# A change to a kernel

A Trainium2 kernel in Tile. Each change is traced through the code before it is run; then its result is given, and at the end why.

## The inputs

From the reference program:

~~~python
kernel_name = 'mk_perceiver_d1_seqx_r2_7e8c6c'
~~~

The reference program's inputs, by name, type and shape:

~~~text
x: float32 [4, 128, 1024]
ctx_2048: float32 [4, 2048, 1024]
L0_xattn_Wq: float32 [1024, 1024]
L0_xattn_bq: float32 [1024]
L0_xattn_Wkv: float32 [1024, 2048]
L0_xattn_bkv: float32 [2048]
L0_xattn_Wp: float32 [1024, 1024]
L0_xattn_bp: float32 [1024]
L0_attn_Wq: float32 [1024, 1024]
L0_attn_bq: float32 [1024]
L0_attn_Wk: float32 [1024, 1024]
L0_attn_bk: float32 [1024]
L0_attn_Wv: float32 [1024, 1024]
L0_attn_bv: float32 [1024]
L0_attn_Wo: float32 [1024, 1024]
L0_attn_bo: float32 [1024]
L0_ffn_gate_up_packed: int32 [5632, 128]
L0_ffn_gate_up_scales: float16 [8, 5632]
L0_ffn_down_packed: int32 [1024, 352]
L0_ffn_down_scales: float16 [22, 1024]
~~~

## The kernel

This version passes the check below.

~~~python
import math
from contextlib import ExitStack
import numpy as np
import concourse.bass as bass
import concourse.tile as tile
from concourse import bass_isa, mybir
from concourse._compat import with_exitstack
from concourse.bass import ts
from concourse.masks import make_causal_mask, make_identity
F32 = mybir.dt.float32
BF16 = mybir.dt.bfloat16
F16 = mybir.dt.float16
I32 = mybir.dt.int32
I16 = mybir.dt.int16
F32R = mybir.dt.float32r
AF = mybir.ActivationFunctionType
ALU = mybir.AluOpType
AX = mybir.AxisListType
PSUM = bass.MemoryType.PSUM
DRAM = bass.MemoryType.DRAM
P = 128
B, S, C = 4, 128, 1024
NT = B * S // P
NC = C // P
H, D = 16, 64
NP = H // 2
NK = 4 * 2048
KB = NK // 512
KT = NK // P
KC = 2048
NKC = NK // KC
INNER = 2816
WORDS = INNER // 8
WT = [(0, 128), (128, 128), (256, 96)]
ROUND = 12582912.0
LOWEST = -3.0e38
F16_UNITS = 16777216.0
UP = 4096.0
FP4_UP = 16384.0
FP4_BITS = 0x8E000000 - (1 << 32)
@with_exitstack
def tile_perceiver(
    ctx: ExitStack,
    tc: tile.TileContext,
    x,
    ctxT,
    xWq,
    xbq,
    xWkv,
    xbkv,
    xWp,
    xbp,
    aWq,
    abq,
    aWk,
    abk,
    aWv,
    abv,
    aWo,
    abo,
    gu_packed,
    gu_scales,
    dn_packed,
    dn_scales,
    rope,
    out,
):
    nc = tc.nc
    const = ctx.enter_context(tc.tile_pool(name="const", bufs=1))
    dram = ctx.enter_context(tc.tile_pool(name="dram", bufs=1, space=DRAM))
    ident = const.tile([P, P], F32, name="ident")
    make_identity(nc, ident)
    ident_b = const.tile([P, P], BF16, name="ident_b")
    make_identity(nc, ident_b)
    ident_h = const.tile([P, P], F16, name="ident_h")
    make_identity(nc, ident_h)
    k_d = dram.tile([NP, P, NK], BF16, name="k_d")
    v_d = dram.tile([NK, C], F32, name="v_d")
    sk_d = dram.tile([H, NK], F32, name="sk_d")
    def load_weight(pool, w, n, name, bufs=None):
        t = pool.tile([P, NC, n], F32, name=name, tag="weight", bufs=bufs)
        src = w.rearrange("(k p) n -> p k n", p=P)
        for k in range(NC):
            nc.sync.dma_start(out=t[:, k, :], in_=src[:, k, :])
        return t
    def load_row(pool, row, n, name):
        t = pool.tile([P, n], F32, name=name)
        nc.sync.dma_start(out=t, in_=row.partition_broadcast(P))
        return t
    def transpose_into(psum, dst, src, columns, scale=1.0):
        for g in range(2):
            pt = psum.tile([P, 4, P], F32, name="pt", tag="pt", bufs=2)
            for i in range(4):
                nc.tensor.transpose(pt[:, i, :], columns(src, 4 * g + i), ident)
            nc.scalar.mul(dst[:, 4 * g : 4 * g + 4, :], pt, scale)
    def chunk(src, k):
        return src[:, ts(k, P)]
    def layernorm(pool, xt, xn):
        st = pool.tile([P, 2, nc.vector.BN_STATS_DIM], F32, name="ln_st", tag="ln_st", bufs=2)
        for i in range(2):
            nc.vector.bn_stats(st[:, i, :], xt[:, ts(i, 512)])
        mv = pool.tile([P, 2], F32, name="ln_mv", tag="ln_mv", bufs=2)
        nc.vector.bn_aggr(mv, st)
        rstd = pool.tile([P, 1], F32, name="ln_rstd", tag="ln_rstd", bufs=2)
        nc.vector.tensor_scalar_add(rstd, mv[:, 1:2], 1e-5)
        nc.scalar.activation(rstd, rstd, AF.Sqrt)
        nc.vector.reciprocal(rstd, rstd)
        nc.vector.tensor_scalar(xn, xt, mv[:, 0:1], rstd, ALU.subtract, ALU.mult)
    def matmul_chunks(ps, lhs, rhs):
        for k in range(NC):
            nc.tensor.matmul(ps, lhsT=lhs(k), rhs=rhs(k), start=(k == 0), stop=(k == NC - 1))
    def split(src, hi, lo, df):
        nc.scalar.mul(hi, src, 1.0 - 0.5 / UP)
        nc.vector.tensor_tensor(lo, src, hi, ALU.subtract)
        nc.vector.scalar_tensor_tensor(df, lo, -1.0 - UP, src, ALU.mult, ALU.add)
    def matmul_halves(a, b, lhs, rhs):
        for k in range(NC):
            for i, ps in enumerate((a, a, b)):
                nc.tensor.matmul(
                    ps,
                    lhsT=lhs(i, k),
                    rhs=rhs(i, k),
                    start=(k == 0 and i != 1),
                    stop=(k == NC - 1 and i != 0),
                )
    def heads(t):
        return t.rearrange("p (h d) -> p h d", d=D)
    def quantise(pool, val, n, s_out, out_b, pre=1.0):
        am = pool.tile([P, n], F32, name="am", tag="am", bufs=2)
        nc.vector.tensor_reduce(am, heads(val), AX.X, ALU.max, apply_absolute_value=True)
        if pre != 1.0:
            nc.vector.tensor_scalar_mul(am, am, pre)
        nc.vector.tensor_scalar(s_out, am, 1.0 / 127.0, 1e-8, ALU.mult, ALU.max)
        rs = pool.tile([P, n], F32, name="rs", tag="rs", bufs=2)
        nc.vector.reciprocal(rs, s_out)
        if pre != 1.0:
            nc.vector.tensor_scalar_mul(rs, rs, pre)
        sc = pool.tile([P, n * D], F32, name="qsc", tag="qsc", bufs=1)
        nc.vector.tensor_tensor(
            heads(sc), heads(val), rs.unsqueeze(2).to_broadcast([P, n, D]), ALU.mult
        )
        nc.vector.tensor_scalar(out_b, sc, ROUND, ROUND, ALU.add, ALU.subtract)
    xq = ExitStack()
    qpool = xq.enter_context(tc.tile_pool(name="qpool", bufs=1))
    qT = qpool.tile([P, NP, NT * P], BF16, name="qT")
    sq = qpool.tile([P, NT, H], F32, name="sq")
    nsq = qpool.tile([P, NT, H], F32, name="nsq")
    sv = qpool.tile([P, C], F32, name="sv")
    rsv = qpool.tile([P, C], F32, name="rsv")
    kvstack = ExitStack()
    kv_w = kvstack.enter_context(tc.tile_pool(name="kv_w", bufs=1))
    sk = kv_w.tile([P, H, KT], F32, name="sk")
    vmax = kv_w.tile([P, C], F32, name="vmax")
    nc.vector.memset(vmax, 0.0)
    w_src = xWkv.rearrange("(k p) n -> p k n", p=P)
    def load_halves(i):
        w3 = []
        for k in range(NC):
            raw = kv_w.tile([P, C], F32, name="w_raw", tag="w_raw", bufs=2)
            nc.sync.dma_start(out=raw, in_=w_src[:, k, ts(i, C)])
            parts = [
                kv_w.tile([P, C], F32R, name=f"w_{n}", tag=f"w_{n}", bufs=NC + 1) for n in "hld"
            ]
            split(raw, *parts)
            nc.vector.tensor_scalar_mul(parts[1], parts[1], UP)
            w3.append(parts)
        bias = kv_w.tile([P, C], F32, name="bkv", tag="bkv")
        nc.sync.dma_start(out=bias, in_=xbkv[ts(i, C)].partition_broadcast(P))
        return w3, bias
    with tc.tile_pool(name="q_w", bufs=1) as q_w, tc.tile_pool(
        name="q_ps", bufs=2, space=PSUM
    ) as q_ps:
        xts = []
        for t in range(NT):
            xt = q_w.tile([P, C], F32, name=f"xt{t}", tag="xt", bufs=2)
            nc.sync.dma_start(out=xt, in_=x[ts(t, P), :])
            xts.append(xt)
        wq_src = xWq.rearrange("(k p) n -> p k n", p=P)
        wqs = {}
        for n in range(2):
            for k in range(NC):
                wqs[n, k] = q_w.tile([P, 512], F32, name=f"wq{n}_{k}", tag="wq", bufs=NC + 1)
                nc.sync.dma_start(out=wqs[n, k], in_=wq_src[:, k, ts(n, 512)])
        bq = load_row(q_w, xbq, C, "bq")
        halves = load_halves(0)
        xnTs = []
        for t in range(NT):
            xn = q_w.tile([P, C], F32, name=f"xn{t}", tag="xn", bufs=1)
            layernorm(q_w, xts[t], xn)
            xnT = q_w.tile([P, NC, P], F32, name=f"xnT{t}")
            transpose_into(q_ps, xnT, xn, chunk)
            xnTs.append(xnT)
        for n in range(2):
            for t in range(NT):
                ps = q_ps.tile([P, 512], F32, name="q_ps_t", tag="ps")
                matmul_chunks(ps, lambda k: xnTs[t][:, k, :], lambda k: wqs[n, k])
                qf = q_w.tile([P, 512], F32, name="qf", tag="qf", bufs=2)
                nc.vector.tensor_tensor(qf, ps, bq[:, ts(n, 512)], ALU.add)
                qi = q_w.tile([P, 512], BF16, name="qi", tag="qi", bufs=2)
                quantise(q_w, qf, 8, sq[:, t, ts(n, 8)], qi, pre=1.0 / math.sqrt(D))
                pt = q_ps.tile([P, 4, P], BF16, name="q_pt", tag="ptb")
                for p in range(4):
                    nc.tensor.transpose(pt[:, p, :], qi[:, ts(p, P)], ident_b)
                nc.scalar.copy(qT[:, ts(n, 4), ts(t, P)], pt)
        nc.vector.tensor_scalar_mul(nsq, sq, -1.0)
    kv_c = kvstack.enter_context(tc.tile_pool(name="kv_c", bufs=2))
    kv_t = kvstack.enter_context(tc.tile_pool(name="kv_t", bufs=2))
    kv_ps = kvstack.enter_context(tc.tile_pool(name="kv_ps", bufs=6, space=PSUM))
    tokens = {}
    def load_tokens(s):
        if s < 2 * KT:
            raw = kv_c.tile([P, NC, P], F32, name="c_raw", tag="c_raw")
            nc.sync.dma_start(out=raw, in_=ctxT[s % KT])
            c3 = [kv_c.tile([P, NC, P], F32R, name=f"c_{n}", tag=f"c_{n}") for n in "hld"]
            split(raw, *c3)
            tokens[s] = c3
    def project_tile(s, halves):
        w3, bias = halves
        load_tokens(s + 1)
        c3 = tokens.pop(s)
        f = kv_t.tile([P, C], F32, name="f", tag="f", bufs=3)
        for n in range(2):
            cols = ts(n, 512)
            a = kv_ps.tile([P, 512], F32, name="kv_a", tag="ps")
            b = kv_ps.tile([P, 512], F32, name="kv_b", tag="ps")
            matmul_halves(a, b, lambda i, k: c3[i][:, k, :], lambda i, k: w3[k][i][:, cols])
            fa = kv_t.tile([P, 512], F32, name="fa", tag="fa")
            nc.scalar.mul(fa, a, 1.0 + 1.0 / UP)
            nc.vector.scalar_tensor_tensor(f[:, cols], b, -1.0 / UP, fa, ALU.mult, ALU.add)
        nc.vector.tensor_tensor(f, f, bias, ALU.add)
        return f
    load_tokens(0)
    for tt in range(KT):
        f = project_tile(tt, halves)
        if tt % 2 == 0:
            kst = kv_t.tile([P, NP, 256], BF16, name="kst", tag="kst", bufs=1)
        ki = kv_t.tile([P, C], BF16, name="ki", tag="ki")
        quantise(kv_t, f, H, sk[:, :, tt], ki)
        pt = kv_ps.tile([P, NP, P], BF16, name="kv_pt", tag="ptb", bufs=2)
        for p in range(NP):
            nc.tensor.transpose(pt[:, p, :], ki[:, ts(p, P)], ident_b)
        nc.scalar.copy(kst[:, :, ts(tt % 2, P)], pt)
        if tt % 2 == 1:
            nc.gpsimd.dma_start(
                out=k_d[:, :, ts(tt // 2, 256)].rearrange("h p n -> p h n"), in_=kst
            )
    halves = load_halves(1)
    sk_rows = sk_d.rearrange("(g j) (t n) -> g (j t) n", j=2, n=P)
    for p in range(NP):
        pt = kv_ps.tile([P, P], F32, name="sk_pt", tag="ps")
        nc.tensor.transpose(pt, sk[:, 2 * p : 2 * p + 2, :], ident)
        row = kv_t.tile([P, P], F32, name="sk_row", tag="sk_row")
        nc.scalar.copy(row, pt)
        nc.gpsimd.dma_start(out=sk_rows[p], in_=row)
    for tt in range(KT):
        f = project_tile(KT + tt, halves)
        va = kv_t.tile([P, C], F32, name="va", tag="qsc", bufs=1)
        nc.scalar.activation(va, f, AF.Abs)
        nc.vector.tensor_tensor(vmax, vmax, va, ALU.max)
        nc.gpsimd.dma_start(out=v_d[ts(tt, P), :], in_=f)
    vall = kv_t.tile([P, C], F32, name="vall", tag="qsc", bufs=1)
    nc.gpsimd.partition_all_reduce(vall, vmax, P, bass_isa.ReduceOp.max)
    nc.vector.tensor_scalar(sv, vall, 1.0 / 127.0, 1e-8, ALU.mult, ALU.max)
    nc.vector.reciprocal(rsv, sv)
    kvstack.close()
    opool_s = ExitStack()
    opool = opool_s.enter_context(tc.tile_pool(name="opool", bufs=1))
    xo = opool.tile([P, NT, C], F32, name="xo")
    with tc.tile_pool(name="at", bufs=2) as at, tc.tile_pool(
        name="at_s", bufs=4
    ) as small, tc.tile_pool(name="sc_ps", bufs=2, space=PSUM) as sc_ps, tc.tile_pool(
        name="at_ps", bufs=2, space=PSUM
    ) as at_ps:
        kts, vqs, sks = {}, {}, {}
        def load_pair(p, c):
            kt = at.tile([P, KC], BF16, name=f"kt{p}_{c}", tag="kt", bufs=6)
            nc.sync.dma_start(out=kt, in_=k_d[p, :, ts(c, KC)])
            vq = at.tile([P, KC // P, P], F16, name=f"vq{p}_{c}", tag="vq", bufs=6)
            for g in range(2):
                vf = at.tile([P, 8, P], F32, name=f"vl{p}_{c}_{g}", tag="vl", bufs=2)
                nc.sync.dma_start(
                    out=vf,
                    in_=v_d[ts(2 * c + g, 8 * P), ts(p, P)].rearrange("(t n) d -> n t d", n=P),
                )
                nc.vector.tensor_tensor(
                    vf, vf, rsv[:, ts(p, P)].unsqueeze(1).to_broadcast([P, 8, P]), ALU.mult
                )
                nc.vector.tensor_scalar(
                    vq[:, ts(g, 8), :], vf, ROUND, ROUND, ALU.add, ALU.subtract
                )
            kts[p, c], vqs[p, c] = kt, vq
        def load_scales(h, c):
            t = at.tile([P, KC], F32, name=f"sk{h}_{c}", tag="sk", bufs=5)
            nc.sync.dma_start(out=t, in_=sk_d[h, ts(c, KC)].partition_broadcast(P))
            sks[h, c] = t
        units = [(h, t) for h in range(H) for t in range(NT)]
        state = {}
        def scores(u, c):
            h, t = u
            p, j = divmod(h, 2)
            if t == 0:
                if j == 0:
                    load_pair(p, c)
                load_scales(h, c)
            rows = slice(D * j, D * j + D)
            if c == 0:
                mx = small.tile([P, 2 * NKC], F32, name="mx", tag="mx")
                state[u] = {"mx": mx, "e": [], "a": []}
            e = at.tile([P, KC], F32, name="e", tag="e", bufs=6)
            for g in range(2):
                ps = sc_ps.tile([P, 1024], F32, name="sc", tag="sc")
                for i in range(2):
                    nc.tensor.matmul(
                        ps[:, ts(i, 512)],
                        lhsT=qT[rows, p, ts(t, P)],
                        rhs=kts[p, c][rows, ts(2 * g + i, 512)],
                        start=True,
                        stop=True,
                    )
                nc.vector.tensor_tensor_reduce(
                    out=e[:, ts(g, 1024)],
                    in0=ps,
                    in1=sks[h, c][:, ts(g, 1024)],
                    scale=1.0,
                    scalar=LOWEST,
                    op0=ALU.mult,
                    op1=ALU.max,
                    accum_out=state[u]["mx"][:, 2 * c + g : 2 * c + g + 1],
                )
            state[u]["e"].append(e)
        def exponentials(u):
            h, t = u
            st = state[u]
            m = small.tile([P, 1], F32, name="m", tag="m")
            nc.vector.tensor_reduce(m, st["mx"], AX.X, ALU.max)
            nc.vector.tensor_scalar(
                m, m, nsq[:, t, h : h + 1], math.log(255.0), ALU.mult, ALU.add
            )
            st["sum"] = small.tile([P, NKC], F32, name="sum", tag="sum")
            for c in range(NKC):
                a = at.tile([P, KC], I16, name="a", tag="a", bufs=5)
                st["a"].append(a)
                nc.scalar.activation(
                    a,
                    st["e"][c],
                    AF.Exp,
                    bias=m,
                    scale=sq[:, t, h : h + 1],
                    accum_out=st["sum"][:, c : c + 1],
                )
        def values(u, c):
            h, t = u
            p, j = divmod(h, 2)
            st = state[u]
            if c == 0:
                st["av"] = at_ps.tile([P, D], F32, name="av", tag="av")
            a = st["a"][c].bitcast(F16)
            aT = at.tile([P, KC // P, P], F16, name="aT", tag="aT")
            for g in range(2):
                pt = at_ps.tile([P, 8, P], F16, name="a_pt", tag="a_pt")
                for i in range(8):
                    nc.tensor.transpose(pt[:, i, :], a[:, ts(8 * g + i, P)], ident_h)
                copy = nc.scalar.copy if g else nc.vector.tensor_copy
                copy(aT[:, ts(g, 8), :], pt)
            n = KC // P
            for i in range(n):
                nc.tensor.matmul(
                    st["av"],
                    lhsT=aT[:, i, :],
                    rhs=vqs[p, c][:, i, ts(j, D)],
                    start=(c == 0 and i == 0),
                    stop=(c == NKC - 1 and i == n - 1),
                )
            if c == NKC - 1:
                r = small.tile([P, 1], F32, name="r", tag="r")
                nc.vector.tensor_reduce(r, st["sum"], AX.X, ALU.add)
                nc.vector.reciprocal(r, r)
                nc.vector.tensor_scalar_mul(r, r, F16_UNITS)
                nc.vector.scalar_tensor_tensor(
                    xo[:, t, ts(h, D)], st["av"], r, sv[:, ts(h, D)], ALU.mult, ALU.mult
                )
                del state[u]
        for n in range(len(units) + 1):
            for c in range(NKC):
                if n < len(units):
                    scores(units[n], c)
                if n > 0:
                    values(units[n - 1], c)
            if n < len(units):
                exponentials(units[n])
    xpool = ctx.enter_context(tc.tile_pool(name="xpool", bufs=1, side="right"))
    x1 = xpool.tile([P, NT, C], F32, name="x1")
    def project(pool, psum, src, w, b, res, dst):
        for t in range(NT):
            sT = pool.tile([P, NC, P], F32, name="sT", tag="sT", bufs=2)
            transpose_into(psum, sT, src(t), chunk)
            for n in range(2):
                ps = psum.tile([P, 512], F32, name="pj_ps", tag="ps", bufs=2)
                matmul_chunks(ps, lambda k: sT[:, k, :], lambda k: w[:, k, ts(n, 512)])
                o = dst(t)[:, ts(n, 512)]
                nc.vector.tensor_tensor(o, ps, res(t)[:, ts(n, 512)], ALU.add)
                nc.vector.tensor_tensor(o, o, b[:, ts(n, 512)], ALU.add)
    with tc.tile_pool(name="xp", bufs=1) as xp, tc.tile_pool(
        name="xp_ps", bufs=2, space=PSUM
    ) as xp_ps:
        wp = load_weight(xp, xWp, C, "wp")
        bp = load_row(xp, xbp, C, "bp")
        xr = xp.tile([P, NT, C], F32, name="xr")
        nc.sync.dma_start(out=xr, in_=x.rearrange("(t p) c -> p t c", p=P))
        project(
            xp, xp_ps, lambda t: xo[:, t, :], wp, bp, lambda t: xr[:, t, :], lambda t: x1[:, t, :]
        )
    opool_s.close()
    xq.close()
    with tc.tile_pool(name="sa", bufs=1) as sa, tc.tile_pool(
        name="sa_t", bufs=2
    ) as sa_t, tc.tile_pool(name="sa_ps", bufs=2, space=PSUM) as sa_ps:
        ws = [
            load_weight(sa, w, C, name, bufs=3) for w, name in ((aWq, "awq"), (aWk, "awk"), (aWv, "awv"))
        ]
        bs = [load_row(sa, b, C, name) for b, name in ((abq, "abq_b"), (abk, "abk_b"), (abv, "abv_b"))]
        bo = load_row(sa, abo, C, "abo_b")
        cs = sa.tile([P, 2, D], F32, name="cs")
        nc.sync.dma_start(out=cs, in_=rope.rearrange("i p d -> p i d"))
        mask = sa.tile([P, P], F32, name="mask")
        make_causal_mask(nc, mask, -1e30)
        ao = sa.tile([P, NT, C], F32, name="ao")
        for t in range(NT):
            xn = sa_t.tile([P, C], F32, name="xn", tag="xn")
            layernorm(sa_t, x1[:, t, :], xn)
            xnT = sa_t.tile([P, NC, P], F32, name="xnT", tag="xnT")
            transpose_into(sa_ps, xnT, xn, chunk)
            qkv = []
            for i in range(3):
                f = sa_t.tile([P, C], F32, name=f"f{i}", tag=f"f{i}", bufs=1)
                for n in range(2):
                    ps = sa_ps.tile([P, 512], F32, name="sa_ps_t", tag="ps")
                    matmul_chunks(ps, lambda k: xnT[:, k, :], lambda k: ws[i][:, k, ts(n, 512)])
                    nc.vector.tensor_tensor(f[:, ts(n, 512)], ps, bs[i][:, ts(n, 512)], ALU.add)
                qkv.append(f)
            qkT = []
            for i in range(2):
                f = qkv[i]
                rot = sa_t.tile([P, C], F32, name="rot", tag="rot", bufs=1)
                f2 = f.rearrange("p (h d two) -> p h d two", d=D // 2, two=2)
                r2 = rot.rearrange("p (h d two) -> p h d two", d=D // 2, two=2)
                sin2 = cs[:, 1, :].rearrange("p (d two) -> p d two", two=2)
                for e in range(2):
                    nc.vector.tensor_tensor(
                        r2[:, :, :, e],
                        f2[:, :, :, 1 - e],
                        sin2[:, :, e].unsqueeze(1).to_broadcast([P, H, D // 2]),
                        ALU.mult,
                    )
                nc.vector.tensor_tensor(
                    heads(f), heads(f), cs[:, 0, :].unsqueeze(1).to_broadcast([P, H, D]), ALU.mult
                )
                nc.vector.tensor_tensor(f, f, rot, ALU.add)
                fT = sa_t.tile([P, NC, P], F32, name=f"fT{i}", tag=f"fT{i}", bufs=1)
                transpose_into(sa_ps, fT, f, chunk)
                qkT.append(fT)
            sc = sa_t.tile([P, H, P], F32, name="sc", tag="sc", bufs=1)
            sc_gij = sc.rearrange("p (g i j) n -> p g i j n", i=4, j=2)
            for g in range(2):
                for j in range(2):
                    ps = sa_ps.tile([P, 4, P], F32, name="sa_sc", tag="ps")
                    rows = slice(D * j, D * j + D)
                    for i in range(4):
                        nc.tensor.matmul(
                            ps[:, i, :],
                            lhsT=qkT[0][rows, 4 * g + i, :],
                            rhs=qkT[1][rows, 4 * g + i, :],
                            start=True,
                            stop=True,
                        )
                    nc.vector.tensor_tensor(
                        sc_gij[:, g, :, j, :],
                        ps,
                        mask.unsqueeze(1).to_broadcast([P, 4, P]),
                        ALU.add,
                    )
            mx = sa_t.tile([P, H], F32, name="sa_mx", tag="sa_mx")
            nc.vector.tensor_reduce(mx, sc, AX.X, ALU.max)
            nc.vector.tensor_scalar_mul(mx, mx, -1.0 / math.sqrt(D))
            sm = sa_t.tile([P, H], F32, name="sa_sm", tag="sa_sm")
            for h in range(H):
                nc.scalar.activation(
                    sc[:, h, :],
                    sc[:, h, :],
                    AF.Exp,
                    bias=mx[:, h : h + 1],
                    scale=1.0 / math.sqrt(D),
                    accum_out=sm[:, h : h + 1],
                )
            nc.vector.reciprocal(sm, sm)
            for g in range(2):
                aT = sa_t.tile([P, 8, P], F32, name="sa_aT", tag="sa_aT", bufs=1)
                for q in range(2):
                    pt = sa_ps.tile([P, 4, P], F32, name="sa_pt", tag="pt")
                    for i in range(4):
                        nc.tensor.transpose(pt[:, i, :], sc[:, 8 * g + 4 * q + i, :], ident)
                    nc.scalar.copy(aT[:, ts(q, 4), :], pt)
                po = sa_ps.tile([P, 8, D], F32, name="sa_po", tag="po")
                for i in range(8):
                    nc.tensor.matmul(
                        po[:, i, :],
                        lhsT=aT[:, i, :],
                        rhs=qkv[2][:, ts(8 * g + i, D)],
                        start=True,
                        stop=True,
                    )
                nc.vector.tensor_tensor(
                    heads(ao[:, t, ts(g, 512)]),
                    po,
                    sm[:, ts(g, 8)].unsqueeze(2).to_broadcast([P, 8, D]),
                    ALU.mult,
                )
        wo = load_weight(sa, aWo, C, "awo", bufs=3)
        project(
            sa_t, sa_ps, lambda t: ao[:, t, :], wo, bo, lambda t: x1[:, t, :], lambda t: x1[:, t, :]
        )
    with tc.tile_pool(name="ff", bufs=1) as ff, tc.tile_pool(name="ff_t", bufs=2) as ff_t:
        gs = ff.tile([P, 2 * INNER], F16, name="gs")
        for g in range(8):
            nc.sync.dma_start(out=gs[ts(g, 16), :], in_=gu_scales[g, :].partition_broadcast(16))
        ds = ff.tile([P, len(WT), C], F16, name="ds")
        for i, (_, n) in enumerate(WT):
            for g in range(n // 16):
                nc.sync.dma_start(
                    out=ds[ts(g, 16), i, :], in_=dn_scales[8 * i + g, :].partition_broadcast(16)
                )
        xT = ff.tile([P, NC, NT * P], F32, name="xT")
        hT = ff.tile([P, 8 * len(WT), NT * P], F32, name="hT")
        y = ff.tile([P, NT, C], F32, name="y")
        with tc.tile_pool(name="fl_ps", bufs=2, space=PSUM) as fl_ps:
            for t in range(NT):
                xn = ff_t.tile([P, C], F32, name="xn", tag="xn")
                layernorm(ff_t, x1[:, t, :], xn)
                x8 = xn.rearrange("p (w n) -> p w n", n=8)
                transpose_into(fl_ps, xT[:, :, ts(t, P)], x8, lambda s, k: s[:, :, k], FP4_UP)
        def dequantise(words, scales, rows, n):
            bits = ff_t.tile([P, 8, 512], I32, name="bits", tag="bits", bufs=1)
            for i in range(8):
                nc.vector.tensor_scalar(
                    bits[:rows, i, :n],
                    words,
                    28 - 4 * i,
                    3,
                    ALU.logical_shift_left,
                    ALU.arith_shift_right,
                )
            nc.vector.tensor_scalar(
                bits[:rows, :, :n], bits[:rows, :, :n], FP4_BITS, None, ALU.bitwise_and
            )
            w = ff_t.tile([P, 8, 512], F32, name="w", tag="w")
            halves = bits.bitcast(F16).rearrange("p i (n two) -> p i n two", two=2)
            nc.vector.tensor_tensor(
                w[:rows, :, :n],
                halves[:rows, :, :n, 1],
                scales.unsqueeze(1).to_broadcast([rows, 8, n]),
                ALU.mult,
            )
            return w
        with tc.tile_pool(name="gu_ps", bufs=2, space=PSUM) as gu_ps, tc.tile_pool(
            name="y_ps", bufs=1, space=PSUM
        ) as y_ps:
            at_col = 0
            for i, (_, rows) in enumerate(WT):
                for half in range(4):
                    n = 4 * rows
                    words = ff_t.tile([P, 512], I32, name="gw", tag="gw", bufs=3)
                    nc.sync.dma_start(out=words[:, :n], in_=gu_packed[:, at_col : at_col + n])
                    w = dequantise(words[:, :n], gs[:, at_col : at_col + n], P, n)
                    at_col += n
                    for a in range(2):
                        ps = []
                        for gu in range(2):
                            q = gu_ps.tile([P, 512], F32, name=f"gu{gu}", tag=f"gu{gu}")
                            cols = ts(2 * a + gu, rows)
                            matmul_chunks(
                                q[:rows, :], lambda k: w[:, k, cols], lambda k: xT[:, k, :]
                            )
                            ps.append(q[:rows, :])
                        sg = ff_t.tile([P, 512], F32, name="sg", tag="sg")
                        h = hT[:rows, 8 * i + 2 * half + a, :]
                        nc.scalar.activation(sg[:rows, :], ps[0], AF.Sigmoid)
                        nc.vector.tensor_tensor(sg[:rows, :], sg[:rows, :], ps[0], ALU.mult)
                        nc.vector.tensor_tensor(h, sg[:rows, :], ps[1], ALU.mult)
            ss = ff.tile([P, NT, 2], F32, name="ss")
            for n in range(2):
                yps = [y_ps.tile([P, 512], F32, name=f"y{t}", tag=f"y{t}") for t in range(NT)]
                for i, (w0, rows) in enumerate(WT):
                    words = ff_t.tile([P, 512], I32, name="dw", tag="gw", bufs=3)
                    nc.sync.dma_start(
                        out=words[:rows, :], in_=dn_packed[w0 : w0 + rows, ts(n, 512)]
                    )
                    w = dequantise(words[:rows, :], ds[:rows, i, ts(n, 512)], rows, 512)
                    for k in range(8):
                        for t in range(NT):
                            nc.tensor.matmul(
                                yps[t],
                                lhsT=hT[:rows, 8 * i + k, ts(t, P)],
                                rhs=w[:rows, k, :],
                                start=(i == 0 and k == 0),
                                stop=(i == len(WT) - 1 and k == 7),
                            )
                for t in range(NT):
                    nc.scalar.mul(y[:, t, ts(n, 512)], yps[t], FP4_UP)
                    sqr = ff_t.tile([P, 512], F32, name="sqr", tag="sqr")
                    nc.scalar.activation(
                        sqr, y[:, t, ts(n, 512)], AF.Square, accum_out=ss[:, t, n : n + 1]
                    )
            ms = ff.tile([P, NT], F32, name="ms")
            nc.vector.tensor_reduce(ms, ss, AX.X, ALU.add)
            nc.vector.tensor_scalar(ms, ms, 1.0 / C, 1e-6, ALU.mult, ALU.add)
            nc.scalar.activation(ms, ms, AF.Sqrt)
            nc.vector.reciprocal(ms, ms)
            for t in range(NT):
                nc.vector.scalar_tensor_tensor(
                    y[:, t, :], y[:, t, :], ms[:, t : t + 1], x1[:, t, :], ALU.mult, ALU.add
                )
                nc.sync.dma_start(out=out[ts(t, P), :], in_=y[:, t, :])
def _rope_table():
    pos = np.arange(S, dtype=np.float32)[:, None]
    exps = -np.arange(0, D, 2, dtype=np.float32) / np.float32(D)
    thetas = np.repeat(np.power(np.float32(10000.0), exps), 2)
    angles = pos * thetas[None, :]
    sin = np.sin(angles)
    sin[:, 0::2] = -sin[:, 0::2]
    return np.stack([np.cos(angles), sin]).astype(np.float32)
def _by_nibble(a):
    a = a.reshape(2, WORDS, 8, a.shape[-1])
    parts = [a[:, w0 : w0 + n].transpose(2, 0, 1, 3).reshape(-1, a.shape[-1]) for w0, n in WT]
    return np.ascontiguousarray(np.concatenate(parts).T)
def kernel(**inputs):
    import concourse.bacc as bacc
    from concourse.bass_utils import run_bass_kernel_spmd
    a = {k: np.asarray(v) for k, v in inputs.items()}
    ctx = a["ctx_2048"].reshape(KT, P, NC, P).transpose(0, 3, 2, 1)
    arrays = {"x": a["x"].reshape(B * S, C), "ctxT": ctx}
    for n in ("Wq", "bq", "Wkv", "bkv", "Wp", "bp"):
        arrays[f"x{n}"] = a[f"L0_xattn_{n}"]
    for n in ("Wq", "bq", "Wk", "bk", "Wv", "bv", "Wo", "bo"):
        arrays[f"a{n}"] = a[f"L0_attn_{n}"]
    arrays["gu_packed"] = _by_nibble(a["L0_ffn_gate_up_packed"])
    arrays["gu_scales"] = _by_nibble(a["L0_ffn_gate_up_scales"].T)
    arrays["dn_packed"] = a["L0_ffn_down_packed"].T
    arrays["dn_scales"] = a["L0_ffn_down_scales"]
    arrays["rope"] = _rope_table()
    arrays = {f"in_{k}": np.ascontiguousarray(v) for k, v in arrays.items()}
    nc = bacc.Bacc("TRN2", target_bir_lowering=False, num_devices=1)
    args = [
        nc.dram_tensor(k, v.shape, mybir.dt.from_np(v.dtype), kind="ExternalInput").ap()
        for k, v in arrays.items()
    ]
    args.append(nc.dram_tensor("out", (B * S, C), F32, kind="ExternalOutput").ap())
    with tile.TileContext(nc) as tc:
        tile_perceiver(tc, *args)
    r = run_bass_kernel_spmd(nc, [arrays], core_ids=[0])
    return r.results[0]["out"].reshape(B, S, C)
~~~

## The check

Each version is built for the chip and then run in the instruction-level simulator with its race detector on. The run must end, and the outputs must be finite and agree with the reference within bounds. A version can fail by a data race, a semaphore race, a deadlock, NaN or inf, wrong values, a read of memory that it has not written, or a refusal by the build. The simulator fills memory that was never written with NaN and refuses most reads of bytes that still belong to an earlier tile. Tile gives a tile its slot at its first write; tiles of one tag take their slots in the order in which the code first writes them, while other ready work may be reordered; a deadlock over slots is found when the kernel is built. The race detector takes semaphore waits and drains, with what follows from them, as order. Queue order serves between TensorE's matmuls and transposes, except in the row-tile case below; on another engine it does not order a compute instruction's write after an earlier compute instruction's read, whatever the distance. It also counts as data races, when nothing orders them, two engines on one PSUM bank and 32-partition quadrant, reads included; two matmuls from different row tiles of one tiling mode into one bank and quadrant; and two Pool instructions in which different Q7 cores both read or both write the same 16 partitions, the cores being counted from each operand's start partition. A wait on an engine's compute instruction covers its earlier compute instructions. Most reads of SBUF or PSUM bytes last written under another tensor's name are refused, padding included.

## Change 1, to the kernel above

~~~diff
--- before.py
+++ after.py
@@ -31,7 +31,9 @@
 NKC = NK // KC
 INNER = 2816
 WORDS = INNER // 8
-WT = [(0, 128), (128, 128), (256, 96)]
+NI = INNER // P
+WHOLE = 2
+REST = (NI - 8 * WHOLE) // 2
 ROUND = 12582912.0
 LOWEST = -3.0e38
 F16_UNITS = 16777216.0
@@ -62,6 +64,7 @@
     gu_scales,
     dn_packed,
     dn_scales,
+    nibbles,
     rope,
     out,
 ):
@@ -77,6 +80,8 @@
     k_d = dram.tile([NP, P, NK], BF16, name="k_d")
     v_d = dram.tile([NK, C], F32, name="v_d")
     sk_d = dram.tile([H, NK], F32, name="sk_d")
+    gu_d = dram.tile([2 * NI, P, NC, P], F32, name="gu_d")
+    dn_d = dram.tile([2, NI // 2, P, 2, 512], F32, name="dn_d")
     def load_weight(pool, w, n, name, bufs=None):
         t = pool.tile([P, NC, n], F32, name=name, tag="weight", bufs=bufs)
         src = w.rearrange("(k p) n -> p k n", p=P)
@@ -159,7 +164,7 @@
             raw = kv_w.tile([P, C], F32, name="w_raw", tag="w_raw", bufs=2)
             nc.sync.dma_start(out=raw, in_=w_src[:, k, ts(i, C)])
             parts = [
-                kv_w.tile([P, C], F32R, name=f"w_{n}", tag=f"w_{n}", bufs=NC + 1) for n in "hld"
+                kv_w.tile([P, C], F32R, name=f"w_{n}", tag=f"w_{n}", bufs=NC) for n in "hld"
             ]
             split(raw, *parts)
             nc.vector.tensor_scalar_mul(parts[1], parts[1], UP)
@@ -218,7 +223,7 @@
         w3, bias = halves
         load_tokens(s + 1)
         c3 = tokens.pop(s)
-        f = kv_t.tile([P, C], F32, name="f", tag="f", bufs=3)
+        f = kv_t.tile([P, C], F32, name="f", tag="f", bufs=2)
         for n in range(2):
             cols = ts(n, 512)
             a = kv_ps.tile([P, 512], F32, name="kv_a", tag="ps")
@@ -244,6 +249,57 @@
             nc.gpsimd.dma_start(
                 out=k_d[:, :, ts(tt // 2, 256)].rearrange("h p n -> p h n"), in_=kst
             )
+    shifts = const.tile([P, 2], I32, name="shifts")
+    nc.sync.dma_start(out=shifts, in_=nibbles)
+    def load_words(src, rows, cols, g_src, g0):
+        words = kv_t.tile([P, 512], I32, name="words", tag="words")
+        scales = kv_t.tile([P, 512], F16, name="scales", tag="scales")
+        n = rows.stop - rows.start
+        for at in range(0, P, n):
+            nc.sync.dma_start(out=words[at : at + n, :], in_=src[rows, cols])
+        for g in range(8):
+            nc.sync.dma_start(
+                out=scales[ts(g, 16), :],
+                in_=g_src[g0 + g % (n // 16), cols].partition_broadcast(16),
+            )
+        return words, scales
+    def expand(words, scales, by, n, dst):
+        bits = kv_t.tile([P, C], I32, name="bits", tag="bits", bufs=1)
+        b3 = bits.rearrange("p (i n) -> p i n", n=n)
+        for i, shift in enumerate(by):
+            nc.vector.tensor_scalar(
+                b3[:, i, :], words, shift, 3, ALU.logical_shift_left, ALU.arith_shift_right
+            )
+        nc.vector.tensor_scalar(bits, bits, FP4_BITS, None, ALU.bitwise_and)
+        w = kv_w.tile([P, C], F32, name="w_ffn", tag="w_raw", bufs=2)
+        nc.vector.tensor_tensor(
+            w.rearrange("p (i n) -> p i n", n=n),
+            b3.bitcast(F16).rearrange("p i (n two) -> p i n two", two=2)[:, :, :, 1],
+            scales.unsqueeze(1).to_broadcast([P, len(by), n]),
+            ALU.mult,
+        )
+        nc.gpsimd.dma_start(out=dst, in_=w.rearrange("p (i n) -> p i n", n=n))
+    def ffn_weights():
+        for u in range(2 * NI):
+            if u % 4 == 0:
+                words, scales = load_words(gu_packed, slice(0, P), ts(u // 4, 512), gu_scales, 0)
+            cols = ts(u % 4, P)
+            by = [28 - 4 * i for i in range(8)]
+            yield expand(words[:, cols], scales[:, cols], by, P, gu_d[u])
+        for n in range(2):
+            cols = ts(n, 512)
+            for i in range(WHOLE):
+                words, scales = load_words(dn_packed, slice(P * i, P * i + P), cols, dn_scales, 8 * i)
+                for k in range(0, 8, 2):
+                    by = [28 - 4 * k, 24 - 4 * k]
+                    yield expand(words, scales, by, 512, dn_d[n, 4 * i + k // 2])
+            for q in range(REST):
+                w0 = P * WHOLE + 32 * q
+                words, scales = load_words(
+                    dn_packed, slice(w0, w0 + 32), cols, dn_scales, 8 * WHOLE + 2 * q
+                )
+                by = [shifts[:, i : i + 1] for i in range(2)]
+                yield expand(words, scales, by, 512, dn_d[n, 4 * WHOLE + q])
     halves = load_halves(1)
     sk_rows = sk_d.rearrange("(g j) (t n) -> g (j t) n", j=2, n=P)
     for p in range(NP):
@@ -252,8 +308,11 @@
         row = kv_t.tile([P, P], F32, name="sk_row", tag="sk_row")
         nc.scalar.copy(row, pt)
         nc.gpsimd.dma_start(out=sk_rows[p], in_=row)
+    steps = ffn_weights()
     for tt in range(KT):
         f = project_tile(KT + tt, halves)
+        for _ in range(2 if tt in (KT // 3, 2 * KT // 3) else 1):
+            next(steps, None)
         va = kv_t.tile([P, C], F32, name="va", tag="qsc", bufs=1)
         nc.scalar.activation(va, f, AF.Abs)
         nc.vector.tensor_tensor(vmax, vmax, va, ALU.max)
@@ -520,93 +579,85 @@
             sa_t, sa_ps, lambda t: ao[:, t, :], wo, bo, lambda t: x1[:, t, :], lambda t: x1[:, t, :]
         )
     with tc.tile_pool(name="ff", bufs=1) as ff, tc.tile_pool(name="ff_t", bufs=2) as ff_t:
-        gs = ff.tile([P, 2 * INNER], F16, name="gs")
-        for g in range(8):
-            nc.sync.dma_start(out=gs[ts(g, 16), :], in_=gu_scales[g, :].partition_broadcast(16))
-        ds = ff.tile([P, len(WT), C], F16, name="ds")
-        for i, (_, n) in enumerate(WT):
-            for g in range(n // 16):
-                nc.sync.dma_start(
-                    out=ds[ts(g, 16), i, :], in_=dn_scales[8 * i + g, :].partition_broadcast(16)
-                )
-        xT = ff.tile([P, NC, NT * P], F32, name="xT")
-        hT = ff.tile([P, 8 * len(WT), NT * P], F32, name="hT")
-        y = ff.tile([P, NT, C], F32, name="y")
-        with tc.tile_pool(name="fl_ps", bufs=2, space=PSUM) as fl_ps:
-            for t in range(NT):
-                xn = ff_t.tile([P, C], F32, name="xn", tag="xn")
-                layernorm(ff_t, x1[:, t, :], xn)
-                x8 = xn.rearrange("p (w n) -> p w n", n=8)
-                transpose_into(fl_ps, xT[:, :, ts(t, P)], x8, lambda s, k: s[:, :, k], FP4_UP)
-        def dequantise(words, scales, rows, n):
-            bits = ff_t.tile([P, 8, 512], I32, name="bits", tag="bits", bufs=1)
-            for i in range(8):
-                nc.vector.tensor_scalar(
-                    bits[:rows, i, :n],
-                    words,
-                    28 - 4 * i,
-                    3,
-                    ALU.logical_shift_left,
-                    ALU.arith_shift_right,
-                )
-            nc.vector.tensor_scalar(
-                bits[:rows, :, :n], bits[:rows, :, :n], FP4_BITS, None, ALU.bitwise_and
-            )
-            w = ff_t.tile([P, 8, 512], F32, name="w", tag="w")
-            halves = bits.bitcast(F16).rearrange("p i (n two) -> p i n two", two=2)
-            nc.vector.tensor_tensor(
-                w[:rows, :, :n],
-                halves[:rows, :, :n, 1],
-                scales.unsqueeze(1).to_broadcast([rows, 8, n]),
-                ALU.mult,
-            )
-            return w
-        with tc.tile_pool(name="gu_ps", bufs=2, space=PSUM) as gu_ps, tc.tile_pool(
+        hT = [ff.tile([P, 512], F32, name=f"hT{j}", tag=f"hT{j}") for j in range(NI)]
+        ss = ff.tile([P, NT, 2], F32, name="ss")
+        def load_ffn(src, n):
+            raw = ff_t.tile([P, C], F32, name="fw_raw", tag="fw_raw")
+            nc.sync.dma_start(out=raw.rearrange("p (i n) -> p i n", n=n), in_=src)
+            parts = [ff_t.tile([P, C], F32R, name=f"fw_{c}", tag=f"fw_{c}") for c in "hld"]
+            split(raw, *parts)
+            return [t.rearrange("p (i n) -> p i n", n=n) for t in parts]
+        def joined(pool, a, b, name):
+            fa = ff_t.tile([P, 512], F32, name="fa", tag="fa")
+            nc.scalar.mul(fa, a, 1.0 + 1.0 / UP)
+            t = pool.tile([P, 512], F32, name=name, tag=name)
+            nc.vector.scalar_tensor_tensor(t, b, -1.0 / UP, fa, ALU.mult, ALU.add)
+            return t
+        with tc.tile_pool(name="ff_x", bufs=1) as ff_x, tc.tile_pool(
+            name="ff_g", bufs=2
+        ) as ff_g:
+            x3 = [ff_x.tile([P, NC, NT * P], F32R, name=f"x3_{c}") for c in "hld"]
+            with tc.tile_pool(name="fl_ps", bufs=2, space=PSUM) as fl_ps:
+                for t in range(NT):
+                    xn = ff_g.tile([P, C], F32, name="xn", tag="xn")
+                    layernorm(ff_g, x1[:, t, :], xn)
+                    x8 = xn.rearrange("p (w n) -> p w n", n=8)
+                    xT = ff_g.tile([P, NC, P], F32, name="xT", tag="xT")
+                    transpose_into(fl_ps, xT, x8, lambda s, k: s[:, :, k], FP4_UP)
+                    parts = [x[:, :, ts(t, P)] for x in x3]
+                    split(xT, *parts)
+                    nc.vector.tensor_scalar_mul(parts[1], parts[1], UP)
+            with tc.tile_pool(name="gu_ps", bufs=2, space=PSUM) as gu_ps:
+                for j in range(NI):
+                    gu = []
+                    for i, name in enumerate(("gate", "up")):
+                        w3 = load_ffn(gu_d[2 * j + i], P)
+                        a, b = (
+                            gu_ps.tile([P, 512], F32, name=f"{name}_{c}", tag=f"{name}_{c}")
+                            for c in "ab"
+                        )
+                        matmul_halves(
+                            a, b, lambda i, k: w3[i][:, k, :], lambda i, k: x3[i][:, k, :]
+                        )
+                        gu.append(joined(ff_g, a, b, name))
+                    sg = ff_g.tile([P, 512], F32, name="sg", tag="sg")
+                    nc.scalar.activation(sg, gu[0], AF.Sigmoid)
+                    nc.vector.tensor_tensor(sg, sg, gu[0], ALU.mult)
+                    nc.vector.tensor_tensor(hT[j], sg, gu[1], ALU.mult)
+        with tc.tile_pool(name="ff_h", bufs=1) as ff_h, tc.tile_pool(
             name="y_ps", bufs=1, space=PSUM
         ) as y_ps:
-            at_col = 0
-            for i, (_, rows) in enumerate(WT):
-                for half in range(4):
-                    n = 4 * rows
-                    words = ff_t.tile([P, 512], I32, name="gw", tag="gw", bufs=3)
-                    nc.sync.dma_start(out=words[:, :n], in_=gu_packed[:, at_col : at_col + n])
-                    w = dequantise(words[:, :n], gs[:, at_col : at_col + n], P, n)
-                    at_col += n
-                    for a in range(2):
-                        ps = []
-                        for gu in range(2):
-                            q = gu_ps.tile([P, 512], F32, name=f"gu{gu}", tag=f"gu{gu}")
-                            cols = ts(2 * a + gu, rows)
-                            matmul_chunks(
-                                q[:rows, :], lambda k: w[:, k, cols], lambda k: xT[:, k, :]
-                            )
-                            ps.append(q[:rows, :])
-                        sg = ff_t.tile([P, 512], F32, name="sg", tag="sg")
-                        h = hT[:rows, 8 * i + 2 * half + a, :]
-                        nc.scalar.activation(sg[:rows, :], ps[0], AF.Sigmoid)
-                        nc.vector.tensor_tensor(sg[:rows, :], sg[:rows, :], ps[0], ALU.mult)
-                        nc.vector.tensor_tensor(h, sg[:rows, :], ps[1], ALU.mult)
-            ss = ff.tile([P, NT, 2], F32, name="ss")
+            h3 = [[ff_h.tile([P, 512], F32R, name=f"h3_{c}{j}") for c in "hl"] for j in range(NI)]
+            y = ff_h.tile([P, NT, C], F32, name="y")
             for n in range(2):
-                yps = [y_ps.tile([P, 512], F32, name=f"y{t}", tag=f"y{t}") for t in range(NT)]
-                for i, (w0, rows) in enumerate(WT):
-                    words = ff_t.tile([P, 512], I32, name="dw", tag="gw", bufs=3)
-                    nc.sync.dma_start(
-                        out=words[:rows, :], in_=dn_packed[w0 : w0 + rows, ts(n, 512)]
-                    )
-                    w = dequantise(words[:rows, :], ds[:rows, i, ts(n, 512)], rows, 512)
-                    for k in range(8):
-                        for t in range(NT):
+                yab = [
+                    [y_ps.tile([P, 512], F32, name=f"y{t}_{c}", tag=f"y{t}_{c}") for c in "ab"]
+                    for t in range(NT)
+                ]
+                for j in range(NI):
+                    if n == 0:
+                        hi, lo = h3[j]
+                        nc.scalar.mul(hi, hT[j], 1.0 - 0.5 / UP)
+                        nc.vector.tensor_tensor(lo, hT[j], hi, ALU.subtract)
+                        nc.vector.tensor_scalar_mul(lo, lo, UP)
+                        df = ff.tile([P, 512], F32R, name=f"h3_d{j}", tag=f"hT{j}")
+                        nc.vector.tensor_tensor(df, hi, lo, ALU.subtract)
+                        h3[j].append(df)
+                    if j % 2 == 0:
+                        w3 = load_ffn(dn_d[n, j // 2], 512)
+                    for t in range(NT):
+                        for i, ps in enumerate((yab[t][0], yab[t][0], yab[t][1])):
                             nc.tensor.matmul(
-                                yps[t],
-                                lhsT=hT[:rows, 8 * i + k, ts(t, P)],
-                                rhs=w[:rows, k, :],
-                                start=(i == 0 and k == 0),
-                                stop=(i == len(WT) - 1 and k == 7),
+                                ps,
+                                lhsT=h3[j][i][:, ts(t, P)],
+                                rhs=w3[i][:, j % 2, :],
+                                start=(j == 0 and i != 1),
+                                stop=(j == NI - 1 and i != 0),
                             )
                 for t in range(NT):
-                    nc.scalar.mul(y[:, t, ts(n, 512)], yps[t], FP4_UP)
-                    sqr = ff_t.tile([P, 512], F32, name="sqr", tag="sqr")
+                    yt = joined(ff_h, *yab[t], "yt")
+                    nc.scalar.mul(y[:, t, ts(n, 512)], yt, FP4_UP)
+                    sqr = ff_h.tile([P, 512], F32, name="sqr", tag="sqr")
                     nc.scalar.activation(
                         sqr, y[:, t, ts(n, 512)], AF.Square, accum_out=ss[:, t, n : n + 1]
                     )
@@ -628,10 +679,25 @@
     sin = np.sin(angles)
     sin[:, 0::2] = -sin[:, 0::2]
     return np.stack([np.cos(angles), sin]).astype(np.float32)
-def _by_nibble(a):
-    a = a.reshape(2, WORDS, 8, a.shape[-1])
-    parts = [a[:, w0 : w0 + n].transpose(2, 0, 1, 3).reshape(-1, a.shape[-1]) for w0, n in WT]
-    return np.ascontiguousarray(np.concatenate(parts).T)
+def _inner_order():
+    word, nibble = [], []
+    p = np.arange(P)
+    for j in range(NI):
+        i, k = divmod(j, 8)
+        if i < WHOLE:
+            word.append(P * i + p)
+            nibble.append(k + 0 * p)
+        else:
+            q, odd = divmod(k, 2)
+            word.append(P * WHOLE + 32 * q + p % 32)
+            nibble.append(p // 32 + 4 * odd)
+    return np.concatenate(word) * 8 + np.concatenate(nibble)
+def _by_chunk(a):
+    a = a.reshape(2, INNER, a.shape[-1])[:, _inner_order()]
+    return a.reshape(2, NI, P, -1).transpose(1, 0, 2, 3).reshape(2 * INNER, -1).T
+def _nibbles():
+    s = np.arange(P, dtype=np.int32)[:, None] // 32
+    return 28 - 4 * np.concatenate([s, s + 4], axis=1)
 def kernel(**inputs):
     import concourse.bacc as bacc
     from concourse.bass_utils import run_bass_kernel_spmd
@@ -642,10 +708,11 @@
         arrays[f"x{n}"] = a[f"L0_xattn_{n}"]
     for n in ("Wq", "bq", "Wk", "bk", "Wv", "bv", "Wo", "bo"):
         arrays[f"a{n}"] = a[f"L0_attn_{n}"]
-    arrays["gu_packed"] = _by_nibble(a["L0_ffn_gate_up_packed"])
-    arrays["gu_scales"] = _by_nibble(a["L0_ffn_gate_up_scales"].T)
+    arrays["gu_packed"] = _by_chunk(a["L0_ffn_gate_up_packed"])
+    arrays["gu_scales"] = _by_chunk(a["L0_ffn_gate_up_scales"].T)
     arrays["dn_packed"] = a["L0_ffn_down_packed"].T
     arrays["dn_scales"] = a["L0_ffn_down_scales"]
+    arrays["nibbles"] = _nibbles().astype(np.int32)
     arrays["rope"] = _rope_table()
     arrays = {f"in_{k}": np.ascontiguousarray(v) for k, v in arrays.items()}
     nc = bacc.Bacc("TRN2", target_bir_lowering=False, num_devices=1)
~~~

### Trace

**Step 1: hunks in order.**
- Constants: `WT` goes; `NI = 22`, `WHOLE = 2`, `REST = 3` arrive.
- Signature gains `nibbles`; DRAM tiles `gu_d` [44,128,8,128] and `dn_d` [2,11,128,2,512] are added.
- Tags `w_h/w_l/w_d` fall from 9 to 8 slots and `f` from 3 to 2.
- New `shifts` in `const`; `load_words`, `expand` and the generator `ffn_weights` use tags `words`, `scales`, `bits` in `kv_t` and `w_raw` in `kv_w`.
- The V loop calls `next(steps, None)` once or twice per trip.
- The FFN is rewritten: pools `ff_x`, `ff_g`, `ff_h`, PSUM pools `gu_ps` (four tags, two slots each) and `y_ps` (eight tags, one slot each), F32R operands in three parts.
- Host: `_inner_order`, `_by_chunk` and `_nibbles` replace `_by_nibble`.

**Step 2: does eight slots for the weights deadlock?** `load_halves(0)` fills 8 slots. `load_halves(1)` is written after the K loop, so its first `w_h` needs the last reader, the matmuls of `project_tile(63)`, which come earlier in the code and wait on nothing from the second load. `load_tokens(64)` is also issued inside that call. `f` with two slots is released by `quantise` or by the DMA to `v_d`. `w_ffn` joins `w_raw` at the same 4096 bytes per partition, written after all `w_raw` of `load_halves(1)`; its only later reader is the gpsimd DMA. No cycle forms.

**Step 3: are all weights produced before use?** Yields: 44 for gate/up, then 2 × (2·4 + 3) = 22, in all 66. The loop makes 64 calls plus one extra at `KT // 3 = 21` and at `2 * KT // 3 = 42`: 66. Each `yield expand(...)` runs its work before yielding, so the 66th call still writes `dn_d[1, 10]`. Every block of `gu_d` and `dn_d` is written, and the reads in `load_ffn` come later through DRAM tiles that Tile tracks.

**Step 4: indices of the words.** Gate/up: u=0 loads columns 0..511; u=5 takes `ts(1, P)` of columns 512..1023, global 640..767 = 128·5; u=43 ends at 5632. `_by_chunk` orders columns as (j, gate/up, p), so `gu_d[2*j+i]` is chunk j, half i. The shift for slice i extracts nibble i of word p, matching `s[:, :, k]` of the activations.

Down, whole blocks: k=6, i=1 gives shifts 4 and 0, nibbles 6 and 7, into `dn_d[n, 7]`; the reader at j=14, 15 takes j//2 = 7. `_inner_order` gives j=14 word 128+p, nibble 6. These agree.

Rest: q=2 has w0 = 320, rows 320..351, copied to partitions 0, 32, 64, 96. `_nibbles` gives partition p shift 28−4(p//32) or 28−4(p//32+4). `_inner_order` for j=20, 21 has word 320 + p%32 and nibble p//32 + 4·odd. These agree, with block 10 the last of 11.

**Step 5: scales.** A group is 16 words. For n=128, `g % 8` is g and the row is 8i+g, as before. For n=32, `g % 2` is used, so partition 16g holds words w0 + 16(g%2), group 16+2q+g%2, and the largest row is 21 of 22. All 128 partitions of `words` and `scales` are written before `expand` reads them.

**Step 6: is a pointer shift legal?** `words, shift, 3, ALU.logical_shift_left, ALU.arith_shift_right` now has an I32 [P,1] first scalar and an immediate second. The Trainium skill's page on DVE scalar operands says that in raw-bit mode a 4-byte pointer scalar reaches the lane as raw bits, and an immediate is a raw 32-bit pattern. Both shifts are then integers. One pointer scalar beside an immediate does not break the shared-dtype rule for two pointers. `shifts` is written by DMA in `const` before the first use. How the builder encodes the integer 3 beside a pointer is not printed; this is the remaining doubt here. `b3.bitcast(F16)` on a contiguous [P,i,n] view doubles the last dimension, and `[..., 1]` picks the high half as before.

**Step 7: arithmetic of the three parts.** Let one side be h, l, h−UP·l and the other H, UP·L, H−UP·L. Then a = hH + UP·lL, and b = hH − UP(hL+lH) + UP²·lL. `joined` forms a(1+1/UP) − b/UP = hH + hL + lH + lL. Exactly one side must have its low part scaled: in gate/up `x3` is scaled after `split` and weights are not; in down `lo` of `h3` is multiplied by UP before `df = hi − lo`, and weights are not. Correct both times. The `FP4_UP` factors stay on `xT` and on `yt`.

**Step 8: PSUM.** `gu_ps` holds gate_a, gate_b, up_a, up_b twice: 8 banks, opened after `fl_ps` closes. `y_ps` holds 8 tags of one bank. Flags in down: a starts at j=0, i=0 and stops at j=21, i=1; b starts at j=0, i=2 and stops at j=21, i=2. No bank holds two groups. At n=1 the tiles wait for `joined` of n=0, which waits on nothing later. Each `joined` instruction has one PSUM input.

**Step 9: tag `hT{j}` reused by `h3_d{j}`.** Does `df` wait on itself? It reads `hi` and `lo`, not `hT[j]`; the last reader of `hT[j]` is the subtract before it. The slot frees, `df` fills all 512 columns, and later reads use its own name. At n=1 `h3[j]` already has three entries and the `n == 0` branch is skipped.

**Step 10: SBUF in bytes per partition.** K/V phase: `const` 1056, `qpool` 16896, `kv_w` 118784, `kv_c` 32768, `kv_t` 36096; sum 205600. Down phase: `const` 1056, x1 16384, `ff` 45056+32+32 = 45120, `ff_t` 32768+4096 = 36864, `ff_h` 90112+16384+2048+2048 = 110592; sum 210016. With about 208 KiB usable (229376 less 16384), about 2,800 remain. Attention: 210944 + 32 = 210976; the self-attention phase: about 211488. Both still fit. The gate/up phase is near 178000.

**Step 11: operands of the F32R matmuls.** Every part is written by ScalarE or VectorE with F32R output, `lo` rescaled in place in F32R, `df` too. Stationary slices are 128 columns, moving 512. DMAs move F32 to F32, so no cast occurs. The argument order `dn_scales, nibbles, rope, out` matches the dictionary. `np.ascontiguousarray` covers the transposed results.

**Step 12: weighing.** No certain fault was met. The riskiest new access is the per-partition shift through `shifts[:, i : i + 1]`; the raw-bit rule for pointer scalars closes it, with the immediate's encoding the residue. The second is the tight down-phase space, closed by the byte sum. The forecast is that the version passes; if it fails, refusal or misreading of the mixed shift scalars is likeliest.

Verdict before the run: it passes the check (chance of passing: 80 in 100).

### Result

The version passed the check. It also gave the right result on a Trainium2 chip.

## Why change 1 passed

A near version was refused by the build:

~~~text
ValueError: Not enough space for pool "ff_h" with 132 kb per partition, max_allocated=0 in MemoryType.SB. There was 54.5 kb per partition left
  Pool allocated at kernel.py:626
  line 718, in kernel: tile_perceiver(tc, *args)
~~~

From that version to this one:

~~~diff
--- before.py
+++ after.py
@@ -580,9 +580,8 @@
         )
     with tc.tile_pool(name="ff", bufs=1) as ff, tc.tile_pool(name="ff_t", bufs=2) as ff_t:
-        y = ff.tile([P, NT, C], F32, name="y")
-        hT = ff.tile([P, NI, NT * P], F32, name="hT")
+        hT = [ff.tile([P, 512], F32, name=f"hT{j}", tag=f"hT{j}") for j in range(NI)]
         ss = ff.tile([P, NT, 2], F32, name="ss")
         def load_ffn(src, n):
-            raw = ff_t.tile([P, C], F32, name="fw_raw", tag="fw_raw", bufs=3)
+            raw = ff_t.tile([P, C], F32, name="fw_raw", tag="fw_raw")
             nc.sync.dma_start(out=raw.rearrange("p (i n) -> p i n", n=n), in_=src)
             parts = [ff_t.tile([P, C], F32R, name=f"fw_{c}", tag=f"fw_{c}") for c in "hld"]
@@ -595,12 +594,14 @@
             nc.vector.scalar_tensor_tensor(t, b, -1.0 / UP, fa, ALU.mult, ALU.add)
             return t
-        with tc.tile_pool(name="ff_x", bufs=1) as ff_x:
+        with tc.tile_pool(name="ff_x", bufs=1) as ff_x, tc.tile_pool(
+            name="ff_g", bufs=2
+        ) as ff_g:
             x3 = [ff_x.tile([P, NC, NT * P], F32R, name=f"x3_{c}") for c in "hld"]
             with tc.tile_pool(name="fl_ps", bufs=2, space=PSUM) as fl_ps:
                 for t in range(NT):
-                    xn = ff_t.tile([P, C], F32, name="xn", tag="xn")
-                    layernorm(ff_t, x1[:, t, :], xn)
+                    xn = ff_g.tile([P, C], F32, name="xn", tag="xn")
+                    layernorm(ff_g, x1[:, t, :], xn)
                     x8 = xn.rearrange("p (w n) -> p w n", n=8)
-                    xT = ff_t.tile([P, NC, P], F32, name="xT", tag="xT")
+                    xT = ff_g.tile([P, NC, P], F32, name="xT", tag="xT")
                     transpose_into(fl_ps, xT, x8, lambda s, k: s[:, :, k], FP4_UP)
                     parts = [x[:, :, ts(t, P)] for x in x3]
@@ -619,13 +620,14 @@
                             a, b, lambda i, k: w3[i][:, k, :], lambda i, k: x3[i][:, k, :]
                         )
-                        gu.append(joined(ff_t, a, b, name))
-                    sg = ff_t.tile([P, 512], F32, name="sg", tag="sg")
+                        gu.append(joined(ff_g, a, b, name))
+                    sg = ff_g.tile([P, 512], F32, name="sg", tag="sg")
                     nc.scalar.activation(sg, gu[0], AF.Sigmoid)
                     nc.vector.tensor_tensor(sg, sg, gu[0], ALU.mult)
-                    nc.vector.tensor_tensor(hT[:, j, :], sg, gu[1], ALU.mult)
+                    nc.vector.tensor_tensor(hT[j], sg, gu[1], ALU.mult)
         with tc.tile_pool(name="ff_h", bufs=1) as ff_h, tc.tile_pool(
             name="y_ps", bufs=1, space=PSUM
         ) as y_ps:
-            h3 = [[ff_h.tile([P, 512], F32R, name=f"h3_{c}{j}") for c in "hld"] for j in range(NI)]
+            h3 = [[ff_h.tile([P, 512], F32R, name=f"h3_{c}{j}") for c in "hl"] for j in range(NI)]
+            y = ff_h.tile([P, NT, C], F32, name="y")
             for n in range(2):
                 yab = [
@@ -635,6 +637,11 @@
                 for j in range(NI):
                     if n == 0:
-                        split(hT[:, j, :], *h3[j])
-                        nc.vector.tensor_scalar_mul(h3[j][1], h3[j][1], UP)
+                        hi, lo = h3[j]
+                        nc.scalar.mul(hi, hT[j], 1.0 - 0.5 / UP)
+                        nc.vector.tensor_tensor(lo, hT[j], hi, ALU.subtract)
+                        nc.vector.tensor_scalar_mul(lo, lo, UP)
+                        df = ff.tile([P, 512], F32R, name=f"h3_d{j}", tag=f"hT{j}")
+                        nc.vector.tensor_tensor(df, hi, lo, ALU.subtract)
+                        h3[j].append(df)
                     if j % 2 == 0:
                         w3 = load_ffn(dn_d[n, j // 2], 512)
@@ -649,20 +656,20 @@
                             )
                 for t in range(NT):
-                    yt = joined(ff_t, *yab[t], "yt")
+                    yt = joined(ff_h, *yab[t], "yt")
                     nc.scalar.mul(y[:, t, ts(n, 512)], yt, FP4_UP)
-                    sqr = ff_t.tile([P, 512], F32, name="sqr", tag="sqr")
+                    sqr = ff_h.tile([P, 512], F32, name="sqr", tag="sqr")
                     nc.scalar.activation(
                         sqr, y[:, t, ts(n, 512)], AF.Square, accum_out=ss[:, t, n : n + 1]
                     )
-        ms = ff.tile([P, NT], F32, name="ms")
-        nc.vector.tensor_reduce(ms, ss, AX.X, ALU.add)
-        nc.vector.tensor_scalar(ms, ms, 1.0 / C, 1e-6, ALU.mult, ALU.add)
-        nc.scalar.activation(ms, ms, AF.Sqrt)
-        nc.vector.reciprocal(ms, ms)
-        for t in range(NT):
-            nc.vector.scalar_tensor_tensor(
-                y[:, t, :], y[:, t, :], ms[:, t : t + 1], x1[:, t, :], ALU.mult, ALU.add
-            )
-            nc.sync.dma_start(out=out[ts(t, P), :], in_=y[:, t, :])
+            ms = ff.tile([P, NT], F32, name="ms")
+            nc.vector.tensor_reduce(ms, ss, AX.X, ALU.add)
+            nc.vector.tensor_scalar(ms, ms, 1.0 / C, 1e-6, ALU.mult, ALU.add)
+            nc.scalar.activation(ms, ms, AF.Sqrt)
+            nc.vector.reciprocal(ms, ms)
+            for t in range(NT):
+                nc.vector.scalar_tensor_tensor(
+                    y[:, t, :], y[:, t, :], ms[:, t : t + 1], x1[:, t, :], ALU.mult, ALU.add
+                )
+                nc.sync.dma_start(out=out[ts(t, P), :], in_=y[:, t, :])
 def _rope_table():
     pos = np.arange(S, dtype=np.float32)[:, None]
~~~

The place that could most easily have broken is SBUF space in the down phase. The near version's build stopped at pool "ff_h", which asked for 132 kb with 54.5 kb left.

Those 132 kb are the old `for c in "hld"` list: 22 × 3 × 2048 = 135168 bytes. The older `ff` and `ff_t` were still open beside it.

The passing version removes 82176 bytes per partition, against a shortfall of 77.5 kb:
- `df = ff.tile(..., tag=f"hT{j}")` puts each difference in the slot of the dead `hT[j]`: 45056.
- `ff_g` now holds the layernorm, `xT`, gate, up and `sg` tiles, and closes before `ff_h` opens: 28928.
- Without `bufs=3`, `fw_raw` gives up 4096.
- `yt` and `sqr` drop to one buffer each: 4096.

Moving `y` from `ff` to `ff_h` is neutral by itself. The phase now sums to 210016 bytes. The SBUF skill page gives 224 KiB less 16 KiB, about 208 KiB, so about 2,800 remain.

The reuse, chunk by chunk as here, needs `hT` as 22 separate tiles. It also needs `df` formed without reading `hT[j]`: `nc.vector.tensor_tensor(df, hi, lo, ALU.subtract)`, from `hi` and the scaled `lo`, no longer reads `hT[j]`, whereas `split` reads its source while writing the difference, so a `df` in that slot would have to wait on its own input (not run).

The trace in hindsight. Steps 9 and 10 decided it: the slot reuse without a cycle, and the byte sum of 210016, which recounts. Step 12 ranked the pointer shift above space, while the near version broke on space; the trace still closed both.

Step 11 says "DMAs move F32 to F32"; the new `words` and `shifts` loads are I32 and the `scales` loads F16. Each keeps its dtype, so the conclusion of no cast holds. The other sums recount: 205600, 210976 and 211488.

The pass settles step 6's doubt about the integer 3 beside a pointer shift; the separate chip run gave the right result as well.

To carry over. When a change adds a third part to many resident tiles, add up every pool open in that phase in bytes. Where a new tile takes a dead tile's tag, check that the instruction writing it does not read the dead one.
